# A change to a kernel

A Trainium2 kernel in raw Bass. Each change is traced through the code before it is run; then its result is given, and at the end why.

## The inputs

From the reference program:

~~~python
kernel_name = 'mk_dlrm_tower_d1_rec_r8_62ba59'
~~~

The reference program's inputs, by name, type and shape:

~~~text
dense_ctx: float32 [512, 16]
ids: int32 [512, 32]
tbl_0: float32 [1250, 16]
tbl_1: float32 [125000, 16]
tbl_2: float32 [125000, 16]
tbl_3: float32 [1000, 16]
tbl_4: float32 [1000, 16]
tbl_5: float32 [12500, 16]
tbl_6: float32 [12500, 16]
tbl_7: float32 [1250, 16]
tbl_8: float32 [12500, 16]
tbl_9: float32 [12500, 16]
tbl_10: float32 [12500, 16]
tbl_11: float32 [12500, 16]
tbl_12: float32 [12500, 16]
tbl_13: float32 [125000, 16]
tbl_14: float32 [12500, 16]
tbl_15: float32 [1250, 16]
tbl_16: float32 [125000, 16]
tbl_17: float32 [12500, 16]
tbl_18: float32 [1250, 16]
tbl_19: float32 [1250, 16]
tbl_20: float32 [1000, 16]
tbl_21: float32 [125000, 16]
tbl_22: float32 [125000, 16]
tbl_23: float32 [12500, 16]
tbl_24: float32 [1000, 16]
tbl_25: float32 [1250, 16]
tbl_26: float32 [1000, 16]
tbl_27: float32 [12500, 16]
tbl_28: float32 [1250, 16]
tbl_29: float32 [1000, 16]
tbl_30: float32 [1250, 16]
tbl_31: float32 [12500, 16]
W_top1: float32 [208, 512]
b_top1: float32 [512]
W_top2: float32 [512, 256]
b_top2: float32 [256]
W_top3: float32 [256, 1]
L0_rec_W0: float32 [32, 32, 64]
L0_rec_W1: float32 [32, 64, 64]
L0_rec_W2: float32 [32, 64, 64]
~~~

## The kernel

This version passes the check below.

~~~python
from contextlib import ExitStack
import numpy as np
import concourse.bass as bass
from concourse import mybir
F32 = mybir.dt.float32
BF16 = mybir.dt.bfloat16
I32 = mybir.dt.int32
ALU = mybir.AluOpType
ACT = mybir.ActivationFunctionType
AX_X = mybir.AxisListType.X
B, M, D, H = 512, 32, 16, 64
P = 128
NT = B // P
CH = 512
DC = CH // P
PAIR = 2 * CH
NPAIR = D * P // PAIR
OUT1, OUT2, NCTX = 512, 256, 16
T1 = 5
T2 = M * H // P
PARTS = 3
DMA_TILES = (3, 4, 5, 6, 7, 8, 9, 10, 11, 12, 13, 14, 15)
KEPT_TILES = tuple(t for t in range(T2) if t not in DMA_TILES)
ORDER2 = (3, 4, 5, 0, 6, 7, 8, 1, 9, 10, 11, 2, 12, 13, 14, 15)
ORDER3 = DMA_TILES + KEPT_TILES
POOL_TILES = {("L2", 0): (5, 8, 11), ("L3", 0): (5, 8, 11, 14, 0),
              ("L2", 1): (5, 8, 11), ("L3", 1): (5, 8, 11, 14, 0)}
DVE_SLOTS = 6
POOL_SLOTS = 4
BC_SLOTS = 3
GATHERS_FIRST = 16
TURN_AT, HI_AT, REST_AT, MID_AT, LO_AT, KEEP_AT = 3, 4, 7, 8, 9, 9
AHEAD = (13, 14, 15)
SUM3_AT = 4
def fill_order():
    order = []
    for j in range(2):
        order += [("bc", j, t) for t in ORDER2 if t in KEPT_TILES]
        order += [("rep", j + 1, 0)] + [("shift", j + 1, t) for t in range(T1)]
    return order + [("none", 2, 0)] * (-len(order) % BC_SLOTS)
FILLS = fill_order()
REAL_FILLS = [x for x in FILLS if x[0] != "none"]
FIRST_FILLS = 1 + T1
COPIES = [x for x in FILLS if x[0] in ("bc", "rep")]
PRODUCTS = [(layer, j, t) for j in range(2) for layer, order in (("L2", ORDER2), ("L3", ORDER3)) for t in order]
DVE_PRODUCTS = [x for x in PRODUCTS if x[2] not in POOL_TILES[x[:2]]]
POOL_PRODUCTS = [x for x in PRODUCTS if x[2] in POOL_TILES[x[:2]]]
assert len(AHEAD) == BC_SLOTS
assert len(DVE_PRODUCTS) % DVE_SLOTS == 0 and len(POOL_PRODUCTS) % POOL_SLOTS == 0
assert all(("L2", j, ORDER2[-1]) in DVE_PRODUCTS and ("L3", j, ORDER3[-1]) in DVE_PRODUCTS for j in range(2))
assert all(x in DVE_PRODUCTS for x in PRODUCTS if x[0] == "L2" and x[2] in KEPT_TILES)
def interaction_tower(nc, ids, tables, sel, ident, w0a, w0b, w1, w2, ctx_t,
                      wt1, bt1, wt2, bt2, wt3, x_dram, out):
    with ExitStack() as ctx:
        def sb(name, shape, dt=F32):
            return ctx.enter_context(nc.sbuf_tensor(name, shape, dt))
        def sem(name):
            return ctx.enter_context(nc.semaphore(name))
        idx = sb("idx", [P, M], I32)
        emb = sb("emb", [P, M, D])
        sel_sb = sb("sel_sb", [PARTS * M, sel.shape[1]], BF16)
        id_sb = sb("id_sb", [P, P])
        x_hi = sb("x_hi", [P, CH], BF16)
        x_mid = sb("x_mid", [P, CH], BF16)
        x_lo = sb("x_lo", [P, CH], BF16)
        x_rest = sb("x_rest", [P, CH])
        xp = sb("xp", [PARTS * M, 2, PAIR], BF16)
        x_rep = sb("x_rep", [P, PAIR])
        x_all = sb("x_all", [P, CH])
        x_bc = sb("x_bc", [P, T2, PAIR])
        xk1 = sb("xk1", [P, PAIR])
        xk2 = sb("xk2", [P, PAIR])
        z1 = sb("z1", [P, T1, PAIR])
        z = sb("z", [P, DVE_SLOTS, PAIR])
        zp = sb("zp", [P, POOL_SLOTS, PAIR])
        relu = sb("relu", [P, 2, CH])
        sums = sb("sums", [P, 2, 3, B])
        w0_sb = sb("w0_sb", [P, T1, H])
        w0b_sb = sb("w0b_sb", [P, T1 - 1, H])
        w1_sb = sb("w1_sb", [P, T2, H])
        w2_sb = sb("w2_sb", [P, T2, H])
        wt1a_sb = sb("wt1a_sb", [P, OUT1])
        wt1b_sb = sb("wt1b_sb", [H + NCTX, OUT1])
        wt2_sb = sb("wt2_sb", [P, OUT1 // P, OUT2])
        wt3_sb = sb("wt3_sb", [P, OUT2 // P])
        bt1_sb = sb("bt1_sb", [P, OUT1 // P])
        bt2_sb = sb("bt2_sb", [P, OUT2 // P])
        h_a = sb("h_a", [P, B])
        h_b = sb("h_b", [H + NCTX, B])
        h1 = x_bc[:, 0:2, :].rearrange("p a (c b) -> p (a c) b", b=B)
        h2 = x_bc[:, 2, :].rearrange("p (c b) -> p c b", b=B)
        upper = x_bc[0:H, 3:5, :].rearrange("p a (c b) -> p (a c) b", b=B)[:, 0:3, :]
        y_sb = x_bc[0:1, 5, 0:B]
        acc = ctx.enter_context(nc.psum_tensor("acc", [P, 2, CH], F32))
        bc = ctx.enter_context(nc.psum_tensor("bc", [P, BC_SLOTS, PAIR], F32))
        s_idx = sem("idx_loaded")
        s_go = sem("gathers_may_start")
        s_gathered = sem("rows_gathered")
        s_const = sem("x_constants_loaded")
        s_w = sem("layer_weights_loaded")
        s_wt = sem("tower_weights_loaded")
        s_w0 = sem("w0_folded")
        s_turned = sem("rows_turned")
        s_hi = sem("hi_split")
        s_rest = sem("rest_left")
        s_mid = sem("mid_split")
        s_lo = sem("lo_split")
        s_xp = [sem(f"parts_in_place_{j}") for j in range(2)]
        s_fill = sem("psum_filled")
        s_copy = sem("replica_copied")
        s_all = sem("x_all_ready")
        s_dram = sem("x_in_dram")
        s_xd = {t: sem(f"replica_{t}_loaded") for t in DMA_TILES}
        s_z1 = sem("layer1_products")
        s_z = sem("products_by_vector")
        s_zp = sem("products_by_gpsimd")
        s_used = sem("vector_products_used")
        s_zp_used = sem("gpsimd_products_used")
        s_layer1 = sem("layer1_accumulated")
        s_xk = {n: sem(f"xk{n}_ready") for n in (1, 2)}
        s_relu = {n: sem(f"relu{n}_ready") for n in (1, 2, 3)}
        s_sum = sem("dims_summed")
        s_fold = sem("pairs_folded")
        s_upper = sem("upper_moved")
        s_h = sem("tower_input_ready")
        s_m1 = sem("tower1_accumulated")
        s_h1 = sem("tower1_ready")
        s_m2 = sem("tower2_accumulated")
        s_h2 = sem("tower2_ready")
        s_m3 = sem("tower3_accumulated")
        s_y = sem("y_ready")
        s_out = sem("out_written")
        block = ctx.enter_context(nc.Block())
        def filled(r, kind, j, t=0):
            return FIRST_FILLS + r * len(REAL_FILLS) + REAL_FILLS.index((kind, j, t)) + 1
        def copied(r, kind, j, t=0):
            return 1 + r * len(COPIES) + COPIES.index((kind, j, t)) + 1
        def product(r, layer, j, t):
            return r * len(DVE_PRODUCTS) + DVE_PRODUCTS.index((layer, j, t)) + 1
        def pool_product(r, layer, j, t):
            return r * len(POOL_PRODUCTS) + POOL_PRODUCTS.index((layer, j, t)) + 1
        def product1(r, j, t):
            return T1 * (2 * r + j) + t + 1
        def parts(r, j):
            return 16 * 2 * PARTS * (r + 1 + j // 2)
        def used(r, layer, j, t):
            return DVE_SLOTS + product(r, layer, j, t)
        def pair(r, j):
            return 2 * r + j + 1
        def fill_slot(kind, j, t=0):
            return FILLS.index((kind, j, t)) % BC_SLOTS
        def product_slot(layer, j, t):
            return DVE_PRODUCTS.index((layer, j, t)) % DVE_SLOTS
        def pool_slot(layer, j, t):
            return POOL_PRODUCTS.index((layer, j, t)) % POOL_SLOTS
        def wait_replica(eng, r, layer, j, t):
            if t in DMA_TILES:
                eng.wait_ge(s_xd[t], 16 * 2 * pair(r, j))
            else:
                eng.wait_ge(s_copy, copied(r, "bc", j, t))
        def rows_of(t):
            return P if t < T1 - 1 else M
        @block.sync
        def _(sp):
            def load_indices(tile):
                sp.dma_start(idx[:], ids.rearrange("(t p) f -> t p f", p=P)[tile]).then_inc(s_idx, 16)
            def place_parts(j, chunks=(0, 1)):
                for c in chunks:
                    for n, part in enumerate((x_hi, x_mid, x_lo)):
                        q = (2 * j + c) * M
                        sp.dma_start(xp[n * M:(n + 1) * M, j, c * CH:(c + 1) * CH],
                                     part[q:q + M, :]).then_inc(s_xp[j], 16)
            load_indices(0)
            sp.dma_start(sel_sb[:], sel).then_inc(s_const, 16)
            sp.dma_start(id_sb[:], ident).then_inc(s_const, 16)
            sp.dma_start(w0_sb[:, 0:T1 - 1, :], w0a[:, 0:T1 - 1, :]).then_inc(s_w, 16)
            sp.dma_start(w0_sb[0:M, T1 - 1, :], w0a[0:M, T1 - 1, :]).then_inc(s_w, 16)
            sp.dma_start(w0b_sb[:], w0b).then_inc(s_w, 16)
            sp.dma_start(w1_sb[:], w1.rearrange("m h k -> (m h) k").rearrange("(t p) k -> p t k", p=P)
                         ).then_inc(s_w, 16)
            sp.dma_start(w2_sb[:], w2.rearrange("m h k -> (m h) k").rearrange("(t p) k -> p t k", p=P)
                         ).then_inc(s_w, 16)
            sp.dma_start(wt1a_sb[:], wt1[0:P, :]).then_inc(s_wt, 16)
            sp.dma_start(wt1b_sb[:], wt1[P:P + H + NCTX, :]).then_inc(s_wt, 16)
            sp.dma_start(wt2_sb[:], wt2.rearrange("(t p) n -> p t n", p=P)).then_inc(s_wt, 16)
            sp.dma_start(wt3_sb[:], wt3).then_inc(s_wt, 16)
            sp.dma_start(bt1_sb[:], bt1).then_inc(s_wt, 16)
            sp.dma_start(bt2_sb[:], bt2).then_inc(s_wt, 16)
            sp.dma_start(h_b[H:H + NCTX, :], ctx_t).then_inc(s_wt, 16)
            def store_x(tile):
                sp.wait_ge(s_all, tile + 1)
                for c in range(2 * PAIR // CH):
                    sp.dma_start(x_dram[tile, :, c * CH:(c + 1) * CH], x_all[c * M:(c + 1) * M, :]
                                 ).then_inc(s_dram, 16)
            def load_replicas(tile, j, t):
                for q in range(2):
                    row = x_dram[tile, 2 * t + q:2 * t + q + 1, j * PAIR:(j + 1) * PAIR]
                    sp.dma_start(x_bc[q * H:(q + 1) * H, t, :], row.to_broadcast([H, PAIR])
                                 ).then_inc(s_xd[t], 16)
            def next_replicas(r, j, tile):
                for t in DMA_TILES:
                    if ("L3", j, t) in DVE_PRODUCTS:
                        sp.wait_ge(s_z, product(r, "L3", j, t))
                    else:
                        sp.wait_ge(s_zp, pool_product(r, "L3", j, t))
                    load_replicas(tile, 1 - j, t)
            sp.wait_ge(s_gathered, 16 * M)
            load_indices(1)
            sp.wait_ge(s_lo, 1)
            place_parts(0)
            store_x(0)
            sp.wait_ge(s_dram, 16 * 4)
            for t in DMA_TILES:
                load_replicas(0, 0, t)
            place_parts(1)
            def round_(r, load, more):
                if more:
                    sp.wait_ge(s_gathered, 16 * M * (r + 2))
                if load:
                    load_indices(r + 2)
                next_replicas(r, 0, r)
                if not more:
                    return
                sp.wait_ge(s_lo, r + 2)
                sp.wait_ge(s_fill, filled(r, "bc", 0, KEPT_TILES[-1]))
                place_parts(0)
                store_x(r + 1)
                sp.wait_ge(s_fill, filled(r, "bc", 1, KEPT_TILES[-1]))
                place_parts(1, (0,))
                sp.wait_ge(s_dram, 16 * 4 * (r + 2))
                place_parts(1, (1,))
                next_replicas(r, 1, r + 1)
            with sp.Fori(0, NT - 2) as r:
                round_(r, True, True)
            round_(NT - 2, False, True)
            round_(NT - 1, False, False)
            sp.wait_ge(s_y, 1)
            sp.dma_start(out.rearrange("b n -> n b"), y_sb).then_inc(s_out, 16)
            sp.wait_ge(s_out, 16)
        @block.gpsimd
        def _(pool):
            def gather(first, last):
                for f in range(first, last):
                    nc.gpsimd.indirect_dma_start(
                        emb[:, f, :], None, tables[f],
                        bass.IndirectOffsetOnAxis(idx[:, f:f + 1], axis=0)).then_inc(s_gathered, 16)
            def multiply(r, layer, j):
                xk, s_ready = (xk1, s_xk[1]) if layer == "L2" else (xk2, s_xk[2])
                pool.wait_ge(s_ready, 4 * pair(r, j))
                for which, _, t in [x for x in POOL_PRODUCTS if x[:2] == (layer, j)]:
                    wait_replica(pool, r, layer, j, t)
                    pool.wait_ge(s_zp_used, pool_product(r, layer, j, t))
                    nc.gpsimd.tensor_tensor(zp[:, pool_slot(layer, j, t), :], x_bc[:, t, :], xk[:],
                                            ALU.mult).then_inc(s_zp, 1)
            def start_gather(tile):
                pool.wait_ge(s_turned, tile)
                pool.wait_ge(s_idx, 16 * (tile + 1))
                nc.gpsimd.sem_inc(s_go, 1)
                gather(0, GATHERS_FIRST)
            def round_(r, rest, more):
                multiply(r, "L2", 0)
                if rest:
                    gather(GATHERS_FIRST, M)
                multiply(r, "L3", 0)
                multiply(r, "L2", 1)
                if more:
                    start_gather(r + 2)
                multiply(r, "L3", 1)
            pool.wait_ge(s_idx, 16)
            gather(0, M)
            start_gather(1)
            with pool.Fori(0, NT - 2) as r:
                round_(r, True, True)
            round_(NT - 2, True, False)
            round_(NT - 1, False, False)
        @block.scalar
        def _(act):
            def copy_bc(r, j, t):
                act.wait_ge(s_z, product(r, "L2", j, t))
                nc.scalar.activation(x_bc[:, t, :], bc[:, fill_slot("bc", j, t), :], ACT.Copy).then_inc(s_copy, 1)
            def copy_rep(r, j):
                act.wait_ge(s_fill, filled(r, "rep", j))
                nc.scalar.activation(x_rep[:], bc[:, fill_slot("rep", j), :], ACT.Copy).then_inc(s_copy, 1)
            def split_hi(n):
                act.wait_ge(s_turned, n)
                nc.scalar.activation(x_hi[:], acc[:, 0, :], ACT.Copy).then_inc(s_hi, 1)
            def keep_x(n):
                act.wait_ge(s_rest, n)
                nc.scalar.activation(x_all[:], acc[:, 0, :], ACT.Copy).then_inc(s_all, 1)
            def split_mid(n):
                act.wait_ge(s_rest, n)
                nc.scalar.activation(x_mid[:], x_rest[:], ACT.Copy).then_inc(s_mid, 1)
            def evacuate(layer, at):
                if layer < 3:
                    xk = (xk1, xk2)[layer - 1]
                    for c in range(2):
                        for half in range(2):
                            nc.scalar.activation(xk[half * H:(half + 1) * H, c * CH:(c + 1) * CH],
                                                 acc[c * H:(c + 1) * H, at, :], ACT.Relu).then_inc(s_xk[layer], 1)
                nc.scalar.activation(relu[:, at, :], acc[:, at, :], ACT.Relu).then_inc(s_relu[layer], 1)
            def pass_(r, j, more, turn):
                for n, t in enumerate(ORDER2):
                    if t in KEPT_TILES:
                        copy_bc(r, j, t)
                    if turn and n == HI_AT:
                        split_hi(r + 2)
                    if turn and n == MID_AT:
                        split_mid(r + 2)
                    if turn and n == KEEP_AT:
                        act.wait_ge(s_dram, 16 * 4 * (r + 1))
                        keep_x(r + 2)
                if more:
                    copy_rep(r, j + 1)
                act.wait_ge(s_used, used(r, "L2", j, ORDER2[-1]))
                evacuate(2, j)
                if more:
                    act.wait_ge(s_layer1, pair(r, j + 1))
                    evacuate(1, 1 - j)
                act.wait_ge(s_used, used(r, "L3", j, ORDER3[-1]))
                evacuate(3, j)
            split_hi(1)
            split_mid(1)
            keep_x(1)
            copy_rep(-1, 2)
            act.wait_ge(s_layer1, 1)
            evacuate(1, 0)
            with act.Fori(0, NT - 1) as r:
                pass_(r, 0, True, False)
                pass_(r, 1, True, True)
            pass_(NT - 1, 0, True, False)
            pass_(NT - 1, 1, False, False)
            act.wait_ge(s_fold, 1)
            nc.scalar.activation(upper, sums[H:P, 0, :, :], ACT.Copy).then_inc(s_upper, 1)
            act.wait_ge(s_wt, 16 * 7)
            for n in range(OUT1 // P):
                act.wait_ge(s_m1, n + 1)
                nc.scalar.activation(h1[:, n, :], bc[:, n // 2, (n % 2) * B:(n % 2 + 1) * B], ACT.Relu,
                                     bias=bt1_sb[:, n:n + 1]).then_inc(s_h1, 1)
            for n in range(OUT2 // P):
                act.wait_ge(s_m2, n + 1)
                nc.scalar.activation(h2[:, n, :], bc[:, 2, n * B:(n + 1) * B], ACT.Relu,
                                     bias=bt2_sb[:, n:n + 1]).then_inc(s_h2, 1)
            act.wait_ge(s_m3, 1)
            nc.scalar.activation(y_sb, acc[0:1, 0, :], ACT.Copy).then_inc(s_y, 1)
        @block.vector
        def _(dve):
            def subtract_hi(n):
                dve.wait_ge(s_hi, n)
                nc.vector.tensor_tensor(x_rest[:], acc[:, 0, :], x_hi[:], ALU.subtract).then_inc(s_rest, 1)
            def split_lo(n):
                dve.wait_ge(s_mid, n)
                nc.vector.tensor_tensor(x_lo[:], x_rest[:], x_mid[:], ALU.subtract).then_inc(s_lo, 1)
            def sum_dims(layer, n, j, tile):
                dve.wait_ge(s_relu[layer], n)
                nc.vector.tensor_reduce(sums[:, j, layer - 1, bass.ts(tile, P)],
                                        relu[:, j, :].rearrange("p (d b) -> p b d", b=P),
                                        AX_X, ALU.add).then_inc(s_sum, 1)
            def multiply1(t, n_fill, slot):
                rows = rows_of(t)
                dve.wait_ge(s_fill, n_fill)
                nc.vector.tensor_tensor(z1[0:rows, t, :], bc[0:rows, slot, :], x_rep[0:rows, :],
                                        ALU.mult).then_inc(s_z1, 1)
            def multiply(r, layer, j, t):
                dve.wait_ge(s_used, product(r, layer, j, t))
                out_z = z[:, product_slot(layer, j, t), :]
                if layer == "L2" and t in KEPT_TILES:
                    dve.wait_ge(s_fill, filled(r, "bc", j, t))
                    x = bc[:, fill_slot("bc", j, t), :]
                else:
                    wait_replica(dve, r, layer, j, t)
                    x = x_bc[:, t, :]
                nc.vector.tensor_tensor(out_z, x, (xk1 if layer == "L2" else xk2)[:], ALU.mult).then_inc(s_z, 1)
            def layer2(r, j, steps, turn=False):
                if 0 in steps:
                    dve.wait_ge(s_xk[1], 4 * pair(r, j))
                for n in steps:
                    if ("L2", j, ORDER2[n]) in DVE_PRODUCTS:
                        multiply(r, "L2", j, ORDER2[n])
                    if turn and n == REST_AT:
                        subtract_hi(r + 2)
                    if turn and n == LO_AT:
                        split_lo(r + 2)
            def layers1_and_3(r, j, more):
                if more:
                    dve.wait_ge(s_copy, copied(r, "rep", j + 1))
                    for t in range(T1):
                        multiply1(t, filled(r, "shift", j + 1, t), fill_slot("shift", j + 1, t))
                dve.wait_ge(s_xk[2], 4 * pair(r, j))
                for n, t in enumerate(ORDER3):
                    if ("L3", j, t) in DVE_PRODUCTS:
                        multiply(r, "L3", j, t)
                    if n == 1:
                        sum_dims(2, pair(r, j), j, r)
                    if more and n == 4:
                        sum_dims(1, pair(r, j + 1), 1 - j, r if j == 0 else r + 1)
            def round_(r, more):
                layer2(r, 0, range(SUM3_AT + 1, T2))
                layers1_and_3(r, 0, True)
                layer2(r, 1, range(SUM3_AT + 1))
                sum_dims(3, pair(r, 0), 0, r)
                layer2(r, 1, range(SUM3_AT + 1, T2), more)
                layers1_and_3(r, 1, more)
                if more:
                    layer2(r + 1, 0, range(SUM3_AT + 1))
                sum_dims(3, pair(r, 1), 1, r)
            dve.wait_ge(s_w, 16 * 5)
            for q, rows, t in ((M, M, 0), (2 * M, 2 * M, 0), (0, M, 1)):
                w, wb = w0_sb[q:q + rows, t:T1 - 1, :], w0b_sb[q:q + rows, t:, :]
                nc.vector.tensor_tensor(w, w, wb, ALU.add).then_inc(s_w0, 1)
            subtract_hi(1)
            split_lo(1)
            dve.wait_ge(s_copy, 1)
            for t in range(T1):
                multiply1(t, filled(-1, "shift", 2, t), fill_slot("shift", 2, t))
            layer2(0, 0, range(SUM3_AT + 1))
            sum_dims(1, 1, 0, 0)
            with dve.Fori(0, NT - 1) as r:
                round_(r, True)
            round_(NT - 1, False)
            dve.wait_ge(s_sum, 6 * NT)
            nc.vector.tensor_tensor(sums[:, 0, :, :], sums[:, 0, :, :], sums[:, 1, :, :],
                                    ALU.add).then_inc(s_fold, 1)
            dve.wait_ge(s_fold, 1)
            dve.wait_ge(s_upper, 1)
            for n, dst in enumerate((h_a[0:H, :], h_a[H:P, :], h_b[0:H, :])):
                nc.vector.tensor_tensor(dst, sums[0:H, 0, n, :], upper[:, n, :], ALU.add).then_inc(s_h, 1)
        @block.tensor
        def _(pe):
            def turn(tile):
                pe.wait_ge(s_gathered, 16 * M * (tile + 1))
                for dd, c in np.ndindex(DC, D // DC):
                    d = c * DC + dd
                    mm = nc.tensor.matmul(acc[c * M:(c + 1) * M, 0, dd * P:(dd + 1) * P], emb[:, :, d],
                                          id_sb[:], start=True, stop=True)
                mm.then_inc(s_turned, 1)
            def replicate(slot, kind, j, t):
                n = {"rep": 0, "shift": 1 + t, "bc": 1 + T1 + t}[kind]
                for c in range(2):
                    mm = nc.tensor.matmul(bc[:, slot, c * CH:(c + 1) * CH], sel_sb[:, n * P:(n + 1) * P],
                                          xp[:, j % 2, c * CH:(c + 1) * CH], start=True, stop=True)
                mm.then_inc(s_fill, 1)
            def fill(r, n):
                if FILLS[n % len(FILLS)][0] == "none":
                    return
                kind, j, t = FILLS[n - BC_SLOTS]
                if kind in ("bc", "rep"):
                    pe.wait_ge(s_copy, copied(r, kind, j, t))
                if kind == "shift":
                    pe.wait_ge(s_z1, product1(r, j, t))
                kind, j, t = FILLS[n % len(FILLS)]
                if kind == "rep":
                    pe.wait_ge(s_xp[j % 2], parts(r, j))
                replicate(n % BC_SLOTS, kind, j, t)
            def fill_after(r, kind, j, t, more):
                n = FILLS.index((kind, j, t)) + BC_SLOTS
                if more or n < FILLS.index(("rep", 2, 0)):
                    fill(r, n)
            def accumulate(zt, w, at, first, last):
                for c in range(2):
                    mm = nc.tensor.matmul(acc[c * H:(c + 1) * H, at, :], w, zt[:, c * CH:(c + 1) * CH],
                                          start=first, stop=last)
                return mm
            def layer23(r, layer, j, t, n):
                w = (w1_sb if layer == "L2" else w2_sb)[:, t, :]
                if (layer, j, t) in DVE_PRODUCTS:
                    pe.wait_ge(s_z, product(r, layer, j, t))
                    zt, s_done = z[:, product_slot(layer, j, t), :], s_used
                else:
                    pe.wait_ge(s_zp, pool_product(r, layer, j, t))
                    zt, s_done = zp[:, pool_slot(layer, j, t), :], s_zp_used
                accumulate(zt, w, j, n == 0, n == T2 - 1).then_inc(s_done, 1)
            def layer1(r, j, more):
                fill_after(r, "rep", j, 0, more)
                for t in range(T1):
                    pe.wait_ge(s_z1, product1(r, j, t))
                    rows = rows_of(t)
                    mm = accumulate(z1[0:rows, t, :], w0_sb[0:rows, t, :], j % 2, t == 0, t == T1 - 1)
                    if t == T1 - 1:
                        mm.then_inc(s_layer1, 1)
                    fill_after(r, "shift", j, t, more)
                if j == 2:
                    for n, (kind, _, _) in enumerate(FILLS):
                        if kind == "none":
                            fill(r, n + BC_SLOTS)
            def pass_(r, j, more, with_turn):
                pe.wait_ge(s_relu[1], pair(r, j))
                for n, t in enumerate(ORDER2):
                    layer23(r, "L2", j, t, n)
                    if t in KEPT_TILES and FILLS[FILLS.index(("bc", j, t)) + BC_SLOTS][0] == "bc":
                        fill_after(r, "bc", j, t, more)
                    if n in AHEAD and (more or j == 0):
                        fill(r, FILLS.index(("rep", j + 1, 0)) + AHEAD.index(n))
                    if with_turn and n == TURN_AT:
                        pe.wait_ge(s_relu[3], pair(r, 0))
                        turn(r + 1)
                if j == 0:
                    layer1(r, 1, more)
                elif more:
                    pe.wait_ge(s_all, r + 2)
                    layer1(r, 2, more)
                pe.wait_ge(s_relu[2], pair(r, j))
                for n, t in enumerate(ORDER3):
                    layer23(r, "L3", j, t, n)
            pe.wait_ge(s_const, 16 * 2)
            turn(0)
            pe.wait_ge(s_xp[0], parts(-1, 2))
            for n, (kind, j, t) in enumerate(FILLS):
                if (kind, j) == ("rep", 2) or (kind, j) == ("shift", 2) and t < BC_SLOTS - 1:
                    mm = replicate(n % BC_SLOTS, kind, j, t)
            pe.wait_ge(s_w, 16 * 5)
            pe.wait_ge(s_w0, 3)
            nc.tensor.sem_inc(s_used, DVE_SLOTS)
            nc.tensor.sem_inc(s_zp_used, POOL_SLOTS)
            layer1(-1, 2, True)
            with pe.Fori(0, NT - 1) as r:
                pass_(r, 0, True, False)
                pass_(r, 1, True, True)
            pass_(NT - 1, 0, False, False)
            pass_(NT - 1, 1, False, False)
            pe.wait_ge(s_wt, 16 * 7)
            pe.wait_ge(s_h, 3)
            for n in range(OUT1 // P):
                dst = bc[:, n // 2, (n % 2) * B:(n % 2 + 1) * B]
                nc.tensor.matmul(dst, wt1a_sb[:, n * P:(n + 1) * P], h_a[:], start=True, stop=False)
                nc.tensor.matmul(dst, wt1b_sb[:, n * P:(n + 1) * P], h_b[:], start=False,
                                 stop=True).then_inc(s_m1, 1)
            for n in range(OUT2 // P):
                for c in range(OUT1 // P):
                    pe.wait_ge(s_h1, c + 1)
                    mm = nc.tensor.matmul(bc[:, 2, n * B:(n + 1) * B], wt2_sb[:, c, n * P:(n + 1) * P],
                                          h1[:, c, :], start=(c == 0), stop=(c == OUT1 // P - 1))
                mm.then_inc(s_m2, 1)
            for c in range(OUT2 // P):
                pe.wait_ge(s_h2, c + 1)
                mm = nc.tensor.matmul(acc[0:1, 0, :], wt3_sb[:, c:c + 1], h2[:, c, :],
                                      start=(c == 0), stop=(c == OUT2 // P - 1))
            mm.then_inc(s_m3, 1)
def selections():
    q = np.arange(P)
    rows = [q % M]
    rows += [(q % M + 4 * t + q // M) % M for t in range(T1)]
    rows += [2 * t + q // H for t in range(T2)]
    return np.concatenate([(np.arange(PARTS * M)[:, None] % M == r[None, :]) for r in rows], axis=1)
def kernel(**inputs):
    import ml_dtypes
    import concourse.bacc as bacc
    from concourse.bass_utils import run_bass_kernel_spmd
    nc = bacc.Bacc("TRN2", target_bir_lowering=False, num_devices=1)
    arrays = {}
    def give(name, a):
        a = np.ascontiguousarray(a)
        arrays[name] = a
        return nc.dram_tensor(name, a.shape, mybir.dt.from_np(a.dtype), kind="ExternalInput").ap()
    w0 = np.asarray(inputs["L0_rec_W0"])
    m = np.arange(M)
    shift = np.arange(M // 2 + 1)[:, None]
    direct = w0[m[None, :], (m[None, :] + shift) % M]
    mirror = w0[(m[None, :] + shift) % M, m[None, :]]
    tiled = [a[:16].reshape(4, P, H).transpose(1, 0, 2) for a in (direct, mirror)]
    last = direct[M // 2, np.arange(P) % M][:, None, :]
    args = [
        give("ids_dram", inputs["ids"]),
        [give(f"tbl_{f}_dram", inputs[f"tbl_{f}"]) for f in range(M)],
        give("sel_dram", selections().astype(ml_dtypes.bfloat16)),
        give("ident_dram", np.eye(P, dtype=np.float32)),
        give("w0a_dram", np.concatenate([tiled[0], last], axis=1)),
        give("w0b_dram", tiled[1]),
        give("w1_dram", inputs["L0_rec_W1"]),
        give("w2_dram", inputs["L0_rec_W2"]),
        give("ctx_dram", np.asarray(inputs["dense_ctx"]).T),
        give("wt1_dram", inputs["W_top1"]),
        give("bt1_dram", np.asarray(inputs["b_top1"]).reshape(OUT1 // P, P).T),
        give("wt2_dram", inputs["W_top2"]),
        give("bt2_dram", np.asarray(inputs["b_top2"]).reshape(OUT2 // P, P).T),
        give("wt3_dram", np.asarray(inputs["W_top3"]).reshape(OUT2 // P, P).T),
    ]
    out = nc.dram_tensor("out_dram", (B, 1), F32, kind="ExternalOutput").ap()
    x_dram = nc.dram_tensor("x_dram", (NT, M, 2 * PAIR), F32).ap()
    interaction_tower(nc, *args, x_dram, out)
    return run_bass_kernel_spmd(nc, [arrays], core_ids=[0]).results[0]["out_dram"]
~~~

## The check

Each version is built for the chip and then run in the instruction-level simulator with its race detector on. The run must end, and the outputs must be finite and agree with the reference within bounds. A version can fail by a data race, a semaphore race, a deadlock, NaN or inf, wrong values, a read of memory that it has not written, or a refusal by the build. The simulator fills memory that was never written with NaN and refuses most reads of bytes that still belong to an earlier tile.

## Change 1, to the kernel above

~~~diff
--- before.py
+++ after.py
@@ -31,6 +31,8 @@
 GATHERS_FIRST = 16
 TURN_AT, HI_AT, REST_AT, MID_AT, LO_AT, KEEP_AT = 3, 4, 7, 8, 9, 9
 AHEAD = (13, 14, 15)
+TOWER2_AT, TOWER3_AT = (4, 7), 11
+FOLD_AT, ADD_AT = 4, 8
 SUM3_AT = 4
 def fill_order():
     order = []
@@ -81,16 +83,17 @@
         w2_sb = sb("w2_sb", [P, T2, H])
         wt1a_sb = sb("wt1a_sb", [P, OUT1])
         wt1b_sb = sb("wt1b_sb", [H + NCTX, OUT1])
+        wt1c_sb = sb("wt1c_sb", [P, OUT1])
         wt2_sb = sb("wt2_sb", [P, OUT1 // P, OUT2])
         wt3_sb = sb("wt3_sb", [P, OUT2 // P])
         bt1_sb = sb("bt1_sb", [P, OUT1 // P])
         bt2_sb = sb("bt2_sb", [P, OUT2 // P])
         h_a = sb("h_a", [P, B])
         h_b = sb("h_b", [H + NCTX, B])
-        h1 = x_bc[:, 0:2, :].rearrange("p a (c b) -> p (a c) b", b=B)
-        h2 = x_bc[:, 2, :].rearrange("p (c b) -> p c b", b=B)
-        upper = x_bc[0:H, 3:5, :].rearrange("p a (c b) -> p (a c) b", b=B)[:, 0:3, :]
-        y_sb = x_bc[0:1, 5, 0:B]
+        h1 = z1[:, 0:2, :].rearrange("p a (c b) -> p (a c) b", b=B)
+        h2 = z1[:, 2, :].rearrange("p (c b) -> p c b", b=B)
+        upper = z1[0:H, 3:5, :].rearrange("p a (c b) -> p (a c) b", b=B)[:, 0:3, :]
+        y_sb = z1[0:1, 4, B:2 * B]
         acc = ctx.enter_context(nc.psum_tensor("acc", [P, 2, CH], F32))
         bc = ctx.enter_context(nc.psum_tensor("bc", [P, BC_SLOTS, PAIR], F32))
         s_idx = sem("idx_loaded")
@@ -147,6 +150,9 @@
             return DVE_SLOTS + product(r, layer, j, t)
         def pair(r, j):
             return 2 * r + j + 1
+        tower_parts = (slice(0, B - P), slice(B - P, B))
+        def tower1_psum(n):
+            return bc[:, n // 2, (n % 2) * B:(n % 2 + 1) * B]
         def fill_slot(kind, j, t=0):
             return FILLS.index((kind, j, t)) % BC_SLOTS
         def product_slot(layer, j, t):
@@ -182,6 +188,8 @@
                          ).then_inc(s_w, 16)
             sp.dma_start(wt1a_sb[:], wt1[0:P, :]).then_inc(s_wt, 16)
             sp.dma_start(wt1b_sb[:], wt1[P:P + H + NCTX, :]).then_inc(s_wt, 16)
+            for q in range(2):
+                sp.dma_start(wt1c_sb[q * H:(q + 1) * H, :], wt1[P:P + H, :]).then_inc(s_wt, 16)
             sp.dma_start(wt2_sb[:], wt2.rearrange("(t p) n -> p t n", p=P)).then_inc(s_wt, 16)
             sp.dma_start(wt3_sb[:], wt3).then_inc(s_wt, 16)
             sp.dma_start(bt1_sb[:], bt1).then_inc(s_wt, 16)
@@ -234,7 +242,7 @@
                 round_(r, True, True)
             round_(NT - 2, False, True)
             round_(NT - 1, False, False)
-            sp.wait_ge(s_y, 1)
+            sp.wait_ge(s_y, 2)
             sp.dma_start(out.rearrange("b n -> n b"), y_sb).then_inc(s_out, 16)
             sp.wait_ge(s_out, 16)
         @block.gpsimd
@@ -298,10 +306,30 @@
                             nc.scalar.activation(xk[half * H:(half + 1) * H, c * CH:(c + 1) * CH],
                                                  acc[c * H:(c + 1) * H, at, :], ACT.Relu).then_inc(s_xk[layer], 1)
                 nc.scalar.activation(relu[:, at, :], acc[:, at, :], ACT.Relu).then_inc(s_relu[layer], 1)
-            def pass_(r, j, more, turn):
+            def move_upper(part):
+                act.wait_ge(s_fold, part + 1)
+                cols = tower_parts[part]
+                nc.scalar.activation(upper[:, :, cols], sums[H:P, 0, :, cols], ACT.Copy).then_inc(s_upper, 1)
+            def tower1(part):
+                cols = tower_parts[part]
+                for n in range(OUT1 // P):
+                    act.wait_ge(s_m1, (OUT1 // P) * part + n + 1)
+                    nc.scalar.activation(h1[:, n, cols], tower1_psum(n)[:, cols], ACT.Relu,
+                                         bias=bt1_sb[:, n:n + 1]).then_inc(s_h1, 1)
+            def tower2_and_3(part):
+                cols = tower_parts[part]
+                for n in range(OUT2 // P):
+                    act.wait_ge(s_m2, (OUT2 // P) * part + n + 1)
+                    nc.scalar.activation(h2[:, n, cols], bc[:, 2, n * B:(n + 1) * B][:, cols], ACT.Relu,
+                                         bias=bt2_sb[:, n:n + 1]).then_inc(s_h2, 1)
+                act.wait_ge(s_m3, part + 1)
+                nc.scalar.activation(y_sb[:, cols], acc[0:1, 0, cols], ACT.Copy).then_inc(s_y, 1)
+            def pass_(r, j, more, turn, last=False):
                 for n, t in enumerate(ORDER2):
                     if t in KEPT_TILES:
                         copy_bc(r, j, t)
+                    if last and n == 7:
+                        move_upper(0)
                     if turn and n == HI_AT:
                         split_hi(r + 2)
                     if turn and n == MID_AT:
@@ -316,6 +344,11 @@
                 if more:
                     act.wait_ge(s_layer1, pair(r, j + 1))
                     evacuate(1, 1 - j)
+                if last:
+                    act.wait_ge(s_wt, 16 * 9)
+                    tower1(0)
+                    move_upper(1)
+                    tower2_and_3(0)
                 act.wait_ge(s_used, used(r, "L3", j, ORDER3[-1]))
                 evacuate(3, j)
             split_hi(1)
@@ -328,20 +361,9 @@
                 pass_(r, 0, True, False)
                 pass_(r, 1, True, True)
             pass_(NT - 1, 0, True, False)
-            pass_(NT - 1, 1, False, False)
-            act.wait_ge(s_fold, 1)
-            nc.scalar.activation(upper, sums[H:P, 0, :, :], ACT.Copy).then_inc(s_upper, 1)
-            act.wait_ge(s_wt, 16 * 7)
-            for n in range(OUT1 // P):
-                act.wait_ge(s_m1, n + 1)
-                nc.scalar.activation(h1[:, n, :], bc[:, n // 2, (n % 2) * B:(n % 2 + 1) * B], ACT.Relu,
-                                     bias=bt1_sb[:, n:n + 1]).then_inc(s_h1, 1)
-            for n in range(OUT2 // P):
-                act.wait_ge(s_m2, n + 1)
-                nc.scalar.activation(h2[:, n, :], bc[:, 2, n * B:(n + 1) * B], ACT.Relu,
-                                     bias=bt2_sb[:, n:n + 1]).then_inc(s_h2, 1)
-            act.wait_ge(s_m3, 1)
-            nc.scalar.activation(y_sb, acc[0:1, 0, :], ACT.Copy).then_inc(s_y, 1)
+            pass_(NT - 1, 1, False, False, True)
+            tower1(1)
+            tower2_and_3(1)
         @block.vector
         def _(dve):
             def subtract_hi(n):
@@ -370,6 +392,17 @@
                     wait_replica(dve, r, layer, j, t)
                     x = x_bc[:, t, :]
                 nc.vector.tensor_tensor(out_z, x, (xk1 if layer == "L2" else xk2)[:], ALU.mult).then_inc(s_z, 1)
+            def fold_pairs(part):
+                dve.wait_ge(s_sum, 6 * (NT - 1) + (1 if part == 0 else 5))
+                cols, layers = tower_parts[part], slice(0, 3 - part)
+                nc.vector.tensor_tensor(sums[:, 0, layers, cols], sums[:, 0, layers, cols],
+                                        sums[:, 1, layers, cols], ALU.add).then_inc(s_fold, 1)
+            def add_chunks(part):
+                dve.wait_ge(s_upper, part + 1)
+                dve.wait_ge(s_fold, part + 1)
+                cols = tower_parts[part]
+                for n, dst in enumerate((h_a[0:H, cols], h_a[H:P, cols], h_b[0:H, cols])):
+                    nc.vector.tensor_tensor(dst, sums[0:H, 0, n, cols], upper[:, n, cols], ALU.add).then_inc(s_h, 1)
             def layer2(r, j, steps, turn=False):
                 if 0 in steps:
                     dve.wait_ge(s_xk[1], 4 * pair(r, j))
@@ -393,12 +426,20 @@
                         sum_dims(2, pair(r, j), j, r)
                     if more and n == 4:
                         sum_dims(1, pair(r, j + 1), 1 - j, r if j == 0 else r + 1)
+                    if not more and n == FOLD_AT:
+                        fold_pairs(1)
+                    if not more and n == ADD_AT:
+                        add_chunks(1)
             def round_(r, more):
                 layer2(r, 0, range(SUM3_AT + 1, T2))
                 layers1_and_3(r, 0, True)
+                if not more:
+                    fold_pairs(0)
                 layer2(r, 1, range(SUM3_AT + 1))
                 sum_dims(3, pair(r, 0), 0, r)
                 layer2(r, 1, range(SUM3_AT + 1, T2), more)
+                if not more:
+                    add_chunks(0)
                 layers1_and_3(r, 1, more)
                 if more:
                     layer2(r + 1, 0, range(SUM3_AT + 1))
@@ -417,13 +458,6 @@
             with dve.Fori(0, NT - 1) as r:
                 round_(r, True)
             round_(NT - 1, False)
-            dve.wait_ge(s_sum, 6 * NT)
-            nc.vector.tensor_tensor(sums[:, 0, :, :], sums[:, 0, :, :], sums[:, 1, :, :],
-                                    ALU.add).then_inc(s_fold, 1)
-            dve.wait_ge(s_fold, 1)
-            dve.wait_ge(s_upper, 1)
-            for n, dst in enumerate((h_a[0:H, :], h_a[H:P, :], h_b[0:H, :])):
-                nc.vector.tensor_tensor(dst, sums[0:H, 0, n, :], upper[:, n, :], ALU.add).then_inc(s_h, 1)
         @block.tensor
         def _(pe):
             def turn(tile):
@@ -482,7 +516,37 @@
                     for n, (kind, _, _) in enumerate(FILLS):
                         if kind == "none":
                             fill(r, n + BC_SLOTS)
-            def pass_(r, j, more, with_turn):
+            def tower1(part):
+                cols = tower_parts[part]
+                pe.wait_ge(s_h, 3 * (part + 1))
+                for n in range(OUT1 // P):
+                    dst = tower1_psum(n)[:, cols]
+                    nc.tensor.matmul(dst, wt1a_sb[:, n * P:(n + 1) * P], h_a[:, cols], start=True, stop=False)
+                    mm = nc.tensor.matmul(dst, wt1b_sb[:, n * P:(n + 1) * P], h_b[:, cols], start=False,
+                                          stop=(part == 0))
+                    if part == 0:
+                        mm.then_inc(s_m1, 1)
+            def tower1_last_pair():
+                cols = tower_parts[1]
+                pe.wait_ge(s_sum, 6 * NT)
+                for n in range(OUT1 // P):
+                    nc.tensor.matmul(tower1_psum(n)[:, cols], wt1c_sb[:, n * P:(n + 1) * P], sums[:, 1, 2, cols],
+                                     start=False, stop=True).then_inc(s_m1, 1)
+            def tower2(part, n):
+                cols = tower_parts[part]
+                for c in range(OUT1 // P):
+                    pe.wait_ge(s_h1, (OUT1 // P) * part + c + 1)
+                    mm = nc.tensor.matmul(bc[:, 2, n * B:(n + 1) * B][:, cols], wt2_sb[:, c, n * P:(n + 1) * P],
+                                          h1[:, c, cols], start=(c == 0), stop=(c == OUT1 // P - 1))
+                mm.then_inc(s_m2, 1)
+            def tower3(part):
+                cols = tower_parts[part]
+                for c in range(OUT2 // P):
+                    pe.wait_ge(s_h2, (OUT2 // P) * part + c + 1)
+                    mm = nc.tensor.matmul(acc[0:1, 0, cols], wt3_sb[:, c:c + 1], h2[:, c, cols],
+                                          start=(c == 0), stop=(c == OUT2 // P - 1))
+                mm.then_inc(s_m3, 1)
+            def pass_(r, j, more, with_turn, last=False):
                 pe.wait_ge(s_relu[1], pair(r, j))
                 for n, t in enumerate(ORDER2):
                     layer23(r, "L2", j, t, n)
@@ -498,9 +562,17 @@
                 elif more:
                     pe.wait_ge(s_all, r + 2)
                     layer1(r, 2, more)
+                if last:
+                    pe.wait_ge(s_wt, 16 * 9)
+                    pe.wait_ge(s_copy, copied(r, "bc", j, KEPT_TILES[-1]))
+                    tower1(0)
                 pe.wait_ge(s_relu[2], pair(r, j))
                 for n, t in enumerate(ORDER3):
                     layer23(r, "L3", j, t, n)
+                    if last and n in TOWER2_AT:
+                        tower2(0, TOWER2_AT.index(n))
+                    if last and n == TOWER3_AT:
+                        tower3(0)
             pe.wait_ge(s_const, 16 * 2)
             turn(0)
             pe.wait_ge(s_xp[0], parts(-1, 2))
@@ -516,25 +588,12 @@
                 pass_(r, 0, True, False)
                 pass_(r, 1, True, True)
             pass_(NT - 1, 0, False, False)
-            pass_(NT - 1, 1, False, False)
-            pe.wait_ge(s_wt, 16 * 7)
-            pe.wait_ge(s_h, 3)
-            for n in range(OUT1 // P):
-                dst = bc[:, n // 2, (n % 2) * B:(n % 2 + 1) * B]
-                nc.tensor.matmul(dst, wt1a_sb[:, n * P:(n + 1) * P], h_a[:], start=True, stop=False)
-                nc.tensor.matmul(dst, wt1b_sb[:, n * P:(n + 1) * P], h_b[:], start=False,
-                                 stop=True).then_inc(s_m1, 1)
+            pass_(NT - 1, 1, False, False, True)
+            tower1(1)
+            tower1_last_pair()
             for n in range(OUT2 // P):
-                for c in range(OUT1 // P):
-                    pe.wait_ge(s_h1, c + 1)
-                    mm = nc.tensor.matmul(bc[:, 2, n * B:(n + 1) * B], wt2_sb[:, c, n * P:(n + 1) * P],
-                                          h1[:, c, :], start=(c == 0), stop=(c == OUT1 // P - 1))
-                mm.then_inc(s_m2, 1)
-            for c in range(OUT2 // P):
-                pe.wait_ge(s_h2, c + 1)
-                mm = nc.tensor.matmul(acc[0:1, 0, :], wt3_sb[:, c:c + 1], h2[:, c, :],
-                                      start=(c == 0), stop=(c == OUT2 // P - 1))
-            mm.then_inc(s_m3, 1)
+                tower2(1, n)
+            tower3(1)
 def selections():
     q = np.arange(P)
     rows = [q % M]
~~~

### Trace

1. The diff, in order.
 - Constants: TOWER2_AT (4, 7), TOWER3_AT 11, FOLD_AT 4, ADD_AT 8.
 - SBUF: `wt1c_sb` [128, 512] is new; `h1`, `h2`, `upper`, `y_sb` move from `x_bc` to `z1`.
 - `tower_parts` splits the batch into columns 0:384 and 384:512; `tower1_psum(n)` names four banks of `bc`.
 - SP: two loads on `s_wt`; final wait `s_y` 2.
 - ACT: `move_upper`, `tower1`, `tower2_and_3`, part 0 inside the last pass.
 - DVE: `fold_pairs`, `add_chunks` inside the last round; the tail block is removed.
 - PE: `tower1`, `tower1_last_pair`, `tower2`, `tower3`; part 0 in the last pass, part 1 afterwards.

2. Space. x_bc 65536, z 24576, z1 20480, zp 16384, sums 12288, xk 8192, sel 5632 and the smaller tensors come to 198048 B per partition. With 2048 B more this is 200096, against about 212992 usable. It fits.

3. Aliases in `z1`. `h1` is rows 0:2 (four chunks of 512), `h2` is row 2, and `upper` is row 3 plus the first half of row 4. `y_sb = z1[0:1, 4, B:2 * B]` is the second half of row 4. No two overlap. Can ACT write `upper` while PE still reads layer 1 products? The last products are for (3, 1), read by `layer1(3, 1)` in pass (3, 0). Its `s_layer1` leads ACT to `evacuate(1, 1)`, and DVE waits for that `s_relu[1]` = 8 in `sum_dims(1, ...)` during `layers1_and_3(3, 0, True)`. Only then does `fold_pairs(0)` raise `s_fold`, on which `move_upper(0)` waits. The chain covers every later ACT write to `z1`.

4. Count of `s_sum`. The prologue gives 1. Each full round adds two in `layers1_and_3(r, 0)`, one for layer 3 j=0, two in `layers1_and_3(r, 1)`, and one for layer 3 j=1. After rounds 0, 1, 2 the counts are 7, 13, 19. Number 19 is layer 3, j=1, tile 2, the last producer of columns 0:384. `fold_pairs(0)` waits 6*3+1 = 19: exact.
 In round 3: layer 2 j=0 is 20, layer 1 j=1 is 21, layer 3 j=0 is 22, layer 2 j=1 is 23. `fold_pairs(1)` at n=4 waits 23, after `sum_dims(2, ...)` at n=1. It folds `slice(0, 2)`, whose last producers are 21 and 23. Number 24 is layer 3 j=1 and is awaited by PE with `6 * NT`. DVE alone increments this semaphore, so none of these waits can be met by another engine's increment.

5. Does the last tile lose the unfolded layer 3, j=1? `add_chunks(1)` puts j=0 of layer 3, lower plus upper half, in `h_b`. `tower1_last_pair` multiplies `sums[:, 1, 2, cols]` by `wt1c_sb`, both halves of which hold `wt1[P:P + H, :]`. Contracting 128 partitions adds both H halves with the same rows that `wt1b_sb[0:H]` holds. The sum is complete; the context rows enter once, through `wt1b`. The layer 3 j=0 value is number 22, covered by the wait for 23 before `s_fold` 2.

6. Accumulation bits. For part 1 each of four banks gets wt1a with `start=True`, wt1b with `start=False`, and later wt1c with `start=False`. The Trainium skill's PSUM page states that a first matmul clears the bits of the whole bank in the quadrants written. Does another group's start intervene in a bank? Tower 1's groups are in separate banks, and tower 2 starts only in `bc` slot 2 after `tower1_last_pair`. The wt1a bits therefore stay set for columns 384:512. Part 0's data stays in place and its groups are finished.

7. `bc` reuse at `tower1(0)`. FILLS has 18 entries, bc of j=1 at 9, 10, 11 in slots 0, 1, 2. With `more` False no fill reaches index 12 or above, and AHEAD is skipped for j=1. PE waits `copied(3, "bc", 1, 2)` = 1+24+6+1 = 32. ACT's count is 1 + 24 + 7 = 32 at that copy. The copy itself waited for DVE's product, so both readers have finished. Earlier shift readers in DVE were awaited through `s_z1`.

8. Bank conflicts with ACT. `tower1(1)` rewrites banks ACT read for part 0; PE first waits `s_h` 6, whose adds wait `s_upper` 2, and `move_upper(1)` follows ACT's `tower1(0)` in ACT's strict FIFO. Besides, `tower2(0, 0)` waited for `s_h1` 4. `tower2(1, n)` waits `s_h1` from 5 up, after `tower2_and_3(0)` has read slot 2. `tower3(0)` writes `acc` bank 0 while layer 3 accumulates in bank 1. ACT's earlier read of bank 0, `evacuate(3, 0)`, was awaited by DVE's `sum_dims(3, pair(3, 0), 0, 3)` before `add_chunks(0)` and so before PE's `s_h` 3. `tower3(1)` waits `s_h2` 3 and 4, later than ACT's y copy of part 0. All pairs close.

9. Weights. The loads on `s_wt` number wt1a, wt1b, two wt1c, wt2, wt3, bt1, bt2, context: nine, matching 16 * 9 on ACT and PE. The later parts follow those waits on the same engines.

10. Cycles in the last pass. DVE folds part 0 before the j=1 products, so ACT's n=7 wait resolves. DVE then reaches `add_chunks(0)`; `s_upper` 1 needs only the copies of tiles 0 and 1 before it. PE finishes L2, gets `s_h` 3 and gives `s_m1` 1 to 4. ACT does `evacuate(2, 1)` before its `tower1(0)`, so `s_xk[2]` and `s_relu[2]` arrive.
 PE at n=4 needs `s_h1` 4: ACT depends on nothing later. DVE at n=4 folds; at n=8 it waits `s_upper` 2, for which ACT needs `s_fold` 2 from n=4. PE at n=7 needs products up to n=7, all before DVE's wait. PE at n=11 waits `s_h2` 2, ACT needs `s_m2` 2 from n=7. ACT then waits `s_m3` 1 from n=11, which precedes its wait for the last use. After the pass, `s_m1` runs 5 to 8 only from the last-pair matmuls, as ACT expects. The order is acyclic.

11. Disjoint neighbours and operands. `add_chunks(1)` writes `h_a` columns 384:512, apart from the 0:384 that PE reads in `tower1(0)`; `sum_dims` for tile 3 also stays in 384:512 while `fold_pairs(0)` works below. DVE's `add_chunks` waits for its own `s_fold`, so same-engine reads are fenced. Both its inputs start at partition 0. The fp32 matmul has K=128, M=128, N=128 inside one bank. `s_y` totals 2, so the store sees all 512 columns.

12. The counts, banks and values agree throughout. The riskiest new access is ACT's write of `upper` over `z1` in the running last pass, closed by `act.wait_ge(s_fold, part + 1)` behind DVE's wait on `s_relu[1]` = 8. The three-step accumulation in step 6 is next and also closes. The forecast is a pass.

Verdict before the run: it passes the check (chance of passing: 93 in 100).

### Result

The version passed the check.

## Why change 1 passed

A near version failed with a data race:

~~~text
RaceCondition: Single-core race (core 0)
READ(sums) without proper synchronization with prior op WRITE(sums) which is DVE instruction #261, but this READ is only synchronized with DVE instructions through #255.
Prior Instruction I-1945 : DVE TensorReduce wait:S[relu2_ready]>=8 out=[dt.float32@sums_set+2432:[[3072, 128], [1, 128]]] in=[dt.float32@relu_set+512:[[1024, 128], [1, 128], [128, 4]]] op=AluOpType.add axis=AxisListType.X  update:S[dims_summed]++1
[cut]
~~~

From that version to this one:

~~~diff
--- before.py
+++ after.py
@@ -394,5 +394,5 @@
                 nc.vector.tensor_tensor(out_z, x, (xk1 if layer == "L2" else xk2)[:], ALU.mult).then_inc(s_z, 1)
             def fold_pairs(part):
-                dve.wait_ge(s_sum, 6 * (NT - 1) + (1 if part == 0 else 5 - 1))
+                dve.wait_ge(s_sum, 6 * (NT - 1) + (1 if part == 0 else 5))
                 cols, layers = tower_parts[part], slice(0, 3 - part)
                 nc.vector.tensor_tensor(sums[:, 0, layers, cols], sums[:, 0, layers, cols],
~~~

The easiest place to break is `fold_pairs(1)`, which reads sums that the Vector engine itself wrote shortly before. The line that keeps it right is `dve.wait_ge(s_sum, 6 * (NT - 1) + (1 if part == 0 else 5))`, a wait for 23.

`s_sum` stands at 19 after three rounds. In the last round number 20 is layer 2, j=0; 21 is layer 1, j=1; 22 is layer 3, j=0; 23 is layer 2, j=1. Part 1 folds `slice(0, 2)`, so 23 is its last producer.

The near version waited for `5 - 1`, which gives 22. Its message names the write with `S[relu2_ready]>=8`, which is pair(3, 1), at `sums_set+2432`: 1536 + 512 + 384, so j=1, layer 2, tile 3. That is write 23. The part of the message shown does not print the reader, but only the fold's `tensor_tensor` reads j=1, layer 2 of `sums`.

The rule, seen in the message, is that program order on the Vector engine does not order a read after a write; a wait or an explicit drain must cover the write. The Trainium skill's VectorE page agrees that a same-engine read-after-write is unsafe, yet says one intervening Vector op removes the stale read it measured. Tiles 6 and 7 are multiplied in between, so harm on a chip in the near version is doubtful; not run.

In the kernel before the change, `dve.wait_ge(s_sum, 6 * NT)` covered all 24 sums.

The trace in hindsight. The forecast was right. Step 4 decided it: it numbered the sums and showed that `fold_pairs(1)` waits for exactly 23, the one count that the near version lowered. Steps 5 and 6 carry the other real risk, the unfolded layer 3, j=1 sum that `tower1_last_pair` adds with `start=False`. The recount gives 198048 B before and 200096 B after, 32 copies at `tower1(0)`, and nine increments on `s_wt`. The simulator pass settles the aliases in `z1`, the wait order of step 10 and the summed values there; it settles nothing about the chip. Step 12 ranked `upper` over `z1` as riskiest, while the near version broke at the fold's count.

To carry over. When a final wait on a whole count is split into earlier partial waits, number every increment in program order and check that each wait reaches the last producer of the slice read, even when reader and writer share the Vector engine.
